# A change to a kernel

A Trainium2 kernel in Tile for eight cores. Each change is traced through the code before it is run; then its result is given, and at the end why.

## The inputs

From the reference program:

~~~python
kernel_name = 'mk_seq_postln_d1_jaxref_r8_d602ba'
_drawn_inputs = setup_float32
def setup_float32(seed: int=0):
    np.random.seed(seed)
    _w = jnp.asarray
    def _L0_attn_setup():
        import jax, jax.numpy as jnp
        import numpy as np
        DIM = 128
        N_HEADS = 16
        B, T = (2, 256)
        key = jax.random.key(0)
        ks = jax.random.split(key, 9)
        s = 1.0 / np.sqrt(DIM)
        return {'x': jax.random.normal(ks[0], (B, T, DIM), dtype=jnp.float32), 'Wq': jax.random.normal(ks[1], (DIM, DIM), dtype=jnp.float32) * s, 'bq': jnp.zeros((DIM,), dtype=jnp.float32), 'Wk': jax.random.normal(ks[2], (DIM, DIM), dtype=jnp.float32) * s, 'bk': jnp.zeros((DIM,), dtype=jnp.float32), 'Wv': jax.random.normal(ks[3], (DIM, DIM), dtype=jnp.float32) * s, 'bv': jnp.zeros((DIM,), dtype=jnp.float32), 'Wo': jax.random.normal(ks[4], (DIM, DIM), dtype=jnp.float32) * s, 'bo': jnp.zeros((DIM,), dtype=jnp.float32)}
    _L0_attn_in = _L0_attn_setup()
    def _L0_ffn_setup():
        import jax, jax.numpy as jnp
        import numpy as np
        B, S, D, E, F = (2, 128, 128, 14, 256)
        key = jax.random.key(0)
        k0, k1, k2, k3 = jax.random.split(key, 4)
        h = jax.random.normal(k0, (B, S, D), jnp.float32)
        gate_w = jax.random.normal(k1, (E, D), jnp.float32) * 0.02
        w1 = jax.random.normal(k2, (E, D, F), jnp.float32) * (1.0 / np.sqrt(D).astype(np.float32))
        b1 = jnp.zeros((E, F), jnp.float32)
        w2 = jax.random.normal(k3, (E, F, D), jnp.float32) * (1.0 / np.sqrt(F).astype(np.float32))
        b2 = jnp.zeros((E, D), jnp.float32)
        return {'h': h, 'gate_w': gate_w, 'w1': w1, 'b1': b1, 'w2': w2, 'b2': b2}
    _L0_ffn_in = _L0_ffn_setup()
    _d = {'L0_attn_x': _L0_attn_in['x'], 'L0_attn_Wq': _L0_attn_in['Wq'], 'L0_attn_bq': _L0_attn_in['bq'], 'L0_attn_Wk': _L0_attn_in['Wk'], 'L0_attn_bk': _L0_attn_in['bk'], 'L0_attn_Wv': _L0_attn_in['Wv'], 'L0_attn_bv': _L0_attn_in['bv'], 'L0_attn_Wo': _L0_attn_in['Wo'], 'L0_attn_bo': _L0_attn_in['bo'], 'L0_ffn_gate_w': _L0_ffn_in['gate_w'], 'L0_ffn_w1': _L0_ffn_in['w1'], 'L0_ffn_b1': _L0_ffn_in['b1'], 'L0_ffn_w2': _L0_ffn_in['w2'], 'L0_ffn_b2': _L0_ffn_in['b2']}
    _x0 = _d['L0_attn_x']
    _d['L0_attn_x'] = jax.random.normal(jax.random.fold_in(jax.random.key(0), 1), (8, 512, 128), dtype=_x0.dtype)
    del _x0
    return _d
def setup_float32(seed=0):
    import zlib
    import numpy as np
    out = dict(_drawn_inputs(seed))
    spreads = {'L0_attn_bq': (0.0, 0.63),
     'L0_attn_bk': (0.0, 0.8),
     'L0_attn_bv': (0.0, 0.1),
     'L0_attn_bo': (0.0, 0.1),
     'L0_ffn_b1': (0.0, 0.348),
     'L0_ffn_b2': (0.0, 0.1)}
    factors = {}
    for name, (base, spread) in spreads.items():
        noise = np.random.default_rng([zlib.crc32(name.encode()), seed]).standard_normal(out[name].shape)
        drawn = base * np.exp(spread * noise) if base else spread * noise
        out[name] = jnp.asarray(drawn.astype(out[name].dtype))
    for name, factor in factors.items():
        out[name] = (out[name] * factor).astype(out[name].dtype)
    return out
def setup_inputs():
    return {k: jnp.asarray(v).astype(jnp.bfloat16) for k, v in setup_float32(0).items()}
~~~

## The kernel

This version passes the check below.

~~~python
import math
import concourse.bass as bass
import concourse.tile as tile
import concourse.replica_groups as rg
from concourse import mybir
F32 = mybir.dt.float32
BF = mybir.dt.bfloat16
U32 = mybir.dt.uint32
I32 = mybir.dt.int32
ALU = mybir.AluOpType
ACTF = mybir.ActivationFunctionType
AX = mybir.AxisListType
PSUM = bass.MemoryType.PSUM
ENG = mybir.EngineType
D = 128
T = 512
H = 16
E = 14
F = 256
CQ = 20.0
CK = 8.5
SAFE = 1.0e31
SCALE = 1.0 / math.sqrt(float(D))
EPS = 1e-5
def input_shard_spec():
    return {"L0_attn_x": (("core_a", "core_b", "hbm"), None, None)}
def kernel(tc, ins, outs):
    nc = tc.nc
    out = outs[0]
    x_d = ins["L0_attn_x"]
    with (
        tc.tile_pool(name="const", bufs=1) as cp,
        tc.tile_pool(name="work", bufs=2) as wp,
        tc.tile_pool(name="pt", bufs=6) as ppool,
        tc.tile_pool(name="big", bufs=2, space=PSUM) as big,
        tc.tile_pool(name="small", bufs=2, space=PSUM) as small,
        tc.tile_pool(name="accp", bufs=2, space=PSUM) as accp,
        tc.tile_pool(name="dp", bufs=3, space=bass.MemoryType.DRAM) as dp,
        tc.tile_pool(name="hgp", bufs=7) as hgp,
    ):
        def c(shape, dt, name):
            return cp.tile(shape, dt, name=name)
        xq = c([128, 4, D], BF, "xq")
        wn = c([128, 4, D], BF, "wn")
        brow = c([128, 2, D], BF, "brow")
        xn = c([128, 4, D], BF, "xn")
        gn = c([128, D], BF, "gn")
        b2n = c([128, D], BF, "b2n")
        w1 = c([128, E, F], BF, "w1")
        w1l = c([128, E, F], BF, "w1l")
        w2 = c([128, E, 2, D], BF, "w2")
        bpad = c([128, 2, 2, 8, 16], BF, "bpad")
        wz = c([128, 512], BF, "wz")
        onesq = c([128, 128], BF, "onesq")
        warm = c([1, 2], F32, "warm")
        ident = c([128, 128], BF, "ident")
        wqp = c([128, 2, 2, 8, 16], BF, "wqp")
        hmask = c([128, 8, 128], BF, "hmask")
        va = c([128, 4, H, 9], BF, "va")
        mhalf = c([128, 1], F32, "mhalf")
        econ = c([128, 1], F32, "econ")
        epsc = c([128, 1], F32, "epsc")
        iota = c([128, E], F32, "iota")
        kT = c([128, 2, T], BF, "kT")
        qT = c([128, 2, T], BF, "qT")
        Qm = c([128, 4, H, 128], BF, "Qm")
        xT = c([128, 4, 128], BF, "xT")
        xTf = xT[:].rearrange("p b t -> p (b t)")
        wT = c([128, 2, 128], BF, "wT")
        gT = c([128, E], BF, "gT")
        bqk = c([128, 2], F32, "bqk")
        x1T = c([128, 2, 4, 128], BF, "x1T")
        x1 = c([128, 4, 128], F32, "x1")
        hl = c([128, 2, 4, 128], BF, "hl")
        wTt = c([128, 4, 128], BF, "wTt")
        web = c([128, 2, 128], BF, "web")
        wb = c([128, 3, E, 128], BF, "wb")
        wb3 = c([128, E, 128], BF, "wb3")
        good = c([1, 1], F32, "good")
        chk = c([128, 4, H], F32, "chk")
        ind = c([128, 2, 2, 1024], BF, "ind")
        goods = c([1, 8, 1], F32, "goods")
        least = c([1, 1], I32, "least")
        def load():
            nc.vector.memset(warm[:], 0.0)
            nc.vector.memset(bpad[:], 0.0)
            nc.vector.memset(bpad[0:1, 1, :, :, 8:10], 1.0)
            nc.vector.memset(bpad[0:1, 1, :, :, 10:14], 8.0)
            nc.vector.memset(bpad[0:1, 0, :, :, 10:14], -17.75)
            nc.gpsimd.memset(wz[:], 0.0)
            nc.gpsimd.memset(gn[:], 0.0)
            nc.gpsimd.memset(b2n[:], 0.0)
            nc.vector.memset(brow[:], 0.0)
            nc.scalar.activation(warm[:, 1:2], warm[:, 0:1], ACTF.Exp)
            sy = nc.sync
            sy.dma_start(out=xq[:], in_=x_d[0].rearrange("(p b) d -> p b d", b=4))
            sy.dma_start(out=wn[:, 1], in_=ins["L0_attn_Wk"][:, :])
            sy.dma_start(out=wn[:, 0], in_=ins["L0_attn_Wq"][:, :])
            for t, nm in enumerate(("L0_attn_bq", "L0_attn_bk")):
                sy.dma_start(out=bpad[0:1, t].rearrange("o g h i -> o (g h) i")[:, :, 0:8],
                             in_=ins[nm][:].rearrange("(o a i) -> o a i", o=1, i=8))
            sy.dma_start(out=wn[:, 2], in_=ins["L0_attn_Wv"][:, :])
            sy.dma_start(out=wn[:, 3], in_=ins["L0_attn_Wo"][:, :])
            sy.dma_start(out=brow[0:1, 0], in_=ins["L0_attn_bv"][:].unsqueeze(0))
            sy.dma_start(out=gn[0:E], in_=ins["L0_ffn_gate_w"][:, :])
            sy.dma_start(out=brow[0:1, 1], in_=ins["L0_attn_bo"][:].unsqueeze(0))
            for sp in range(2):
                sy.dma_start(out=xn[sp * 64:(sp + 1) * 64],
                             in_=x_d[0].rearrange("(b a s) d -> s a b d", b=4, s=2)[sp])
            sy.dma_start(
                out=w1l[:],
                in_=ins["L0_ffn_w1"][:, D - 1, :].unsqueeze(0).to_broadcast([128, E, F]),
            )
            sy.dma_start(out=w1[0:127], in_=ins["L0_ffn_w1"][:, 0:127, :].rearrange("e d f -> d e f"))
            sy.dma_start(out=w1[127:128], in_=ins["L0_ffn_b1"][:, :].unsqueeze(0))
            sy.dma_start(out=b2n[0:E], in_=ins["L0_ffn_b2"][:, :])
            sy.dma_start(out=w2[:], in_=ins["L0_ffn_w2"][:, :, :].rearrange("e (f h) d -> f e h d", h=2))
            nc.gpsimd.memset(ident[:], 0.0)
            nc.gpsimd.affine_select(
                out=ident[:], in_=ident[:], pattern=[[-1, 128]], compare_op=ALU.not_equal,
                fill=1.0, base=0, channel_multiplier=1)
            nc.vector.memset(wqp[:], 0.0)
            nc.vector.memset(onesq[:], 1.0)
            nc.vector.memset(hmask[:], 1.0)
            nc.gpsimd.affine_select(
                out=hmask[:], in_=hmask[:], pattern=[[-16, 8], [0, 128]], compare_op=ALU.is_ge,
                fill=0.0, base=0, channel_multiplier=1)
            nc.gpsimd.affine_select(
                out=hmask[:], in_=hmask[:], pattern=[[16, 8], [0, 128]], compare_op=ALU.is_ge,
                fill=0.0, base=15, channel_multiplier=-1)
            nc.vector.memset(va[:], 1.0)
            nc.vector.memset(epsc[:], EPS)
        tiles = [(0, 0, 0), (0, 0, 1), (1, 1, 0), (1, 0, 0), (1, 1, 1), (1, 0, 1)]
        for qb in (2, 3):
            for kb in ([0, 2, 1], [0, 3, 1, 2])[qb - 2]:
                for g in range(2):
                    tiles.append((qb, kb, g))
        sc, pt, av, nav = {}, {}, {}, {}
        def S(i):
            qb, kb, g = tiles[i]
            sc[i] = big.tile([128, 2, 512], F32, tag="b", name="sc")
            for hh in range(2):
                nc.tensor.matmul(
                    sc[i][:, hh], lhsT=kT[:, g, kb * 128:(kb + 1) * 128],
                    rhs=Qm[:, qb, g * 8 + hh * 4:g * 8 + hh * 4 + 4].rearrange("p h t -> p (h t)"),
                    start=True, stop=True)
        def X(i):
            qb, kb, g = tiles[i]
            pt[i] = ppool.tile([128, 8, 128], BF, tag="pt", name="pt")
            nc.scalar.activation(pt[i][:].rearrange("p h t -> p (h t)"),
                                 sc[i][:].rearrange("p a t -> p (a t)"), ACTF.Exp, scale=SCALE)
            if kb == qb:
                pv = pt[i][:].rearrange("p h (s a) -> p h s a", s=2)
                nc.gpsimd.affine_select(
                    out=pv, in_=pv, pattern=[[0, 8], [1, 2], [2, 64]], compare_op=ALU.is_ge,
                    fill=0.0, base=0, channel_multiplier=-1)
        def A(i):
            qb, kb, g = tiles[i]
            first = qb not in av
            nav[qb] = nav.get(qb, 0) + 1
            last = nav[qb] == 2 * qb + 2
            if first:
                av[qb] = accp.tile([128, H, 9], F32, tag="a", name=f"av{qb}")
            for h in range(8):
                nc.tensor.matmul(
                    av[qb][:, g * 8 + h], lhsT=pt[i][:, h], rhs=va[:, kb, g * 8 + h],
                    start=first and h == 0, stop=last and h == 7, skip_group_check=True)
        def ln_rs(r, tag):
            st = wp.tile([128, 6], F32, tag="st", name="st")
            mv = wp.tile([128, 2], F32, tag="mv", name="mv")
            nc.vector.bn_stats(st[:], r)
            nc.vector.bn_aggr(mv[:], st[:])
            rs = wp.tile([128, 1], F32, tag="rs", name="rs")
            nc.vector.tensor_scalar(rs[:], mv[:, 1:2], EPS, None, op0=ALU.add)
            nc.gpsimd.tensor_tensor(rs[:], rs[:], mhalf[:], op=ALU.pow)
            return mv, rs
        muls = []
        def fill():
            if muls:
                muls.pop(0)()
        def post(b, gap=(1, 1, 4, 1, 4), a=None):
            guard = a is None
            a = av[b] if guard else a
            rc = wp.tile([128, H], F32, tag="rc", name="rc")
            nc.vector.reciprocal(rc[:], a[:, :, 8])
            if guard and b < 3:
                nc.vector.tensor_tensor(chk[:, b], a[:, :, 8], rc[:], op=ALU.max)
            an = wp.tile([128, H, 8], BF, tag="an", name="an")
            nc.vector.tensor_tensor(an[:], a[:, :, 0:8], rc[:].unsqueeze(2).to_broadcast([128, H, 8]),
                                    op=ALU.mult)
            if guard and b == 3:
                nc.vector.tensor_tensor(chk[:, b], a[:, :, 8], rc[:], op=ALU.max)
            for _ in range(gap[0]):
                yield
            pat = small.tile([128, 128], BF, tag="s", name="pat")
            nc.tensor.transpose(pat[:], an[:].rearrange("p h i -> p (h i)"), ident[:])
            aT = wp.tile([128, 128], BF, tag="aT", name="aT")
            nc.vector.tensor_copy(aT[:], pat[:])
            for _ in range(gap[1]):
                yield
            po = small.tile([128, 128], F32, tag="s", name="po")
            nc.tensor.matmul(po[:], lhsT=onesq[:], rhs=brow[:, 1], start=True, stop=False)
            nc.tensor.matmul(po[:], lhsT=aT[:], rhs=wT[:, 1], start=False, stop=True)
            r = wp.tile([128, 128], F32, tag="r", name="r")
            nc.vector.tensor_tensor(r[:], po[:], xn[:, b], op=ALU.add)
            mv, rs = ln_rs(r[:], "a")
            if guard:
                fill()
            yield
            late = nc.gpsimd if guard and b == 3 else nc.vector
            late.tensor_scalar(x1[:, b], r[:], mv[:, 0:1], rs[:], op0=ALU.subtract, op1=ALU.mult)
            nc.vector.tensor_scalar(hl[:, 0, b, 0:127], r[:, 0:127], mv[:, 0:1], rs[:],
                                    op0=ALU.subtract, op1=ALU.mult)
            late.tensor_tensor(hl[:, 1, b], x1[:, b], hl[:, 0, b], op=ALU.subtract)
            for _ in range(gap[2] - 1):
                yield
            pxt = small.tile([128, 2, 128], BF, tag="s", name="pxt")
            for s in range(2):
                nc.tensor.transpose(pxt[:, s], hl[:, s, b], ident[:])
            nc.vector.tensor_copy(x1T[:, :, b], pxt[:])
            for _ in range(gap[3]):
                yield
            pl = small.tile([128, E], F32, tag="s", name="pl")
            for s in range(2):
                nc.tensor.matmul(pl[:], lhsT=x1T[:, s, b], rhs=gT[:], start=(s == 0), stop=(s == 1))
            lgt = wp.tile([128, E], F32, tag="lg", name="lg")
            lg = lgt[:]
            nc.vector.tensor_copy(lg, pl[:])
            m8 = wp.tile([128, 8], F32, tag="m8", name="m8")
            i8 = wp.tile([128, 8], U32, tag="i8", name="i8")
            nc.vector.max(m8[:], lg)
            u = wp.tile([128, 1], F32, tag="u", name="u")
            nc.vector.tensor_tensor(u[:], m8[:, 1:2], m8[:, 0:1], op=ALU.subtract)
            nc.gpsimd.tensor_tensor(u[:], econ[:], u[:], op=ALU.pow)
            nc.vector.max_index(i8[:], m8[:], lg)
            ix = wp.tile([128, 2], F32, tag="ix", name="ix")
            nc.vector.tensor_copy(ix[:], i8[:, 0:2])
            if guard:
                fill()
            yield
            dn = wp.tile([128, 1], F32, tag="dn", name="dn")
            nc.vector.tensor_scalar(dn[:], u[:], 1.0, 1e-10, op0=ALU.add, op1=ALU.max)
            nc.vector.reciprocal(dn[:], dn[:])
            slow = guard and b == 3
            if slow:
                yield
            wt = wp.tile([128, 2, E], F32, tag="wt", name="wt")
            nc.vector.tensor_scalar(wt[:, 0], iota[:], ix[:, 1:2], u[:], op0=ALU.is_equal, op1=ALU.mult)
            if slow:
                yield
            nc.vector.scalar_tensor_tensor(out=wt[:, 1], in0=iota[:], scalar=ix[:, 0:1], in1=wt[:, 0],
                                           op0=ALU.is_equal, op1=ALU.add)
            if slow:
                yield
            nc.vector.tensor_scalar(web[:, b % 2, 0:E], wt[:, 1], dn[:], None, op0=ALU.mult)
            for _ in range(gap[4] - 1):
                yield
            pwt = small.tile([128, 128], BF, tag="s", name="pwt")
            nc.tensor.transpose(pwt[:], web[:, b % 2], ident[:])
            nc.vector.tensor_copy(wTt[:, b], pwt[:])
            if b < 3:
                wd = dp.tile([E, 128], BF, tag="wd", name="wd")
                nc.sync.dma_start(out=wd[:], in_=wTt[0:E, b])
                nc.sync.dma_start(out=wb[:, b], in_=wd[:].unsqueeze(0).to_broadcast([128, E, 128]))
            yield
        def check():
            red = wp.tile([128, 1], F32, tag="red", name="red")
            okb = wp.tile([128, 1], BF, tag="okb", name="okb")
            for t in range(2):
                for j, (lim, op) in enumerate(((CQ, ALU.is_ge), (-CQ, ALU.is_le)) if t == 0 else
                                              ((CK, ALU.is_ge), (-CK, ALU.is_le))):
                    nc.vector.tensor_scalar(ind[:, t, j], (qT, kT)[t][:].rearrange("p g n -> p (g n)"), lim, None,
                                            op0=op)
                yield
            pnw = accp.tile([128, 512], F32, tag="a", name="pn")
            pn = pnw[:, 0:1]
            nc.tensor.matmul(pnw[:], lhsT=wz[:, 0:128], rhs=wz[:], start=True, stop=True)
            yield
            for j in range(32):
                nc.tensor.matmul(pn, lhsT=ind[:, j // 16, j // 8 % 2, j % 8 * 128:j % 8 * 128 + 128],
                                 rhs=onesq[:, 0:1], start=(j == 0), stop=(j == 31))
            yield
            nc.vector.tensor_reduce(red[:], chk[:].rearrange("p b h -> p (b h)"), axis=AX.X, op=ALU.max)
            yield
            nc.vector.tensor_scalar(red[:], red[:], SAFE, None, op0=ALU.is_le)
            yield
            nc.vector.scalar_tensor_tensor(out=okb[:], in0=pn, scalar=0.5, in1=red[:],
                                           op0=ALU.is_lt, op1=ALU.mult)
            yield
            pc = small.tile([1, 1], F32, tag="s", name="pc")
            nc.tensor.matmul(pc[:], lhsT=okb[:], rhs=onesq[:, 0:1], start=True, stop=True)
            nc.vector.tensor_copy(good[:], pc[:])
            yield
        def redo():
            ctr = wp.tile([128, 128], BF, tag="ctr", name="ctr")
            cv = ctr[:].rearrange("p (s a) -> p s a", s=2)
            nc.gpsimd.memset(ctr[:], 0.0)
            nc.gpsimd.affine_select(out=cv, in_=cv, pattern=[[1, 2], [2, 64]], compare_op=ALU.is_ge,
                                    fill=-1.0e30, base=0, channel_multiplier=-1)
            L = wp.tile([128, 1024], BF, tag="L", name="L")
            nc.vector.memset(L[:], 0.0)
            for t in range(2):
                for g in range(2):
                    pq = small.tile([128, 512], F32, tag="s", name="pq")
                    nc.tensor.matmul(pq[:], lhsT=wqp[:, t, g].rearrange("p h i -> p (h i)"), rhs=xTf[:, :],
                                     start=True, stop=False, skip_group_check=True)
                    for b in range(4):
                        nc.tensor.matmul(pq[:, b * 128:b * 128 + 128],
                                         lhsT=bpad[:, t, g].rearrange("p h i -> p (h i)"), rhs=onesq[:],
                                         start=False, stop=(b == 3), skip_group_check=True)
                    if t == 1:
                        nc.vector.tensor_copy(kT[:, g], pq[:])
                        continue
                    nc.vector.tensor_copy(qT[:, g].rearrange("p (b s a) -> p b s a", s=2, a=64),
                                          pq[:].rearrange("p (b a s) -> p b s a", s=2, a=64))
                    for b in range(4):
                        nc.vector.tensor_tensor(
                            Qm[:, b, g * 8:g * 8 + 8],
                            qT[:, g, b * 128:b * 128 + 128].unsqueeze(1).to_broadcast([128, 8, 128]),
                            hmask[:], op=ALU.mult)
            for qb in range(4):
                m = wp.tile([128, H], F32, tag="m", name="m")
                w = (qb + 1) * 128
                for h in range(H):
                    sp = small.tile([128, 512], F32, tag="s", name="sp")
                    nc.tensor.matmul(sp[:, 0:w], lhsT=Qm[:, qb, h], rhs=kT[:, h // 8, 0:w],
                                     start=True, stop=False, skip_group_check=True)
                    nc.tensor.matmul(sp[:, w - 128:w], lhsT=ctr[:], rhs=ident[:],
                                     start=False, stop=True, skip_group_check=True)
                    nc.vector.tensor_reduce(m[:, h:h + 1], sp[:, 0:w], axis=AX.X, op=ALU.max)
                nc.vector.tensor_scalar(m[:], m[:], -1.0, None, op0=ALU.mult)
                for g in range(2):
                    mg = m[:, g * 8:g * 8 + 8]
                    nc.vector.tensor_copy(L[:, 8:1024:144], mg)
                    nc.vector.tensor_tensor(L[:, 9:1024:144], mg, L[:, 8:1024:144], op=ALU.subtract)
                    for hh in range(2):
                        z = small.tile([128, 4, 128], F32, tag="s", name="z")
                        for i in range(4):
                            hl_ = hh * 4 + i
                            nc.tensor.matmul(z[:, i], lhsT=L[:, hl_ * 128:hl_ * 128 + 128], rhs=ident[:],
                                             start=(i == 0), stop=(i == 3), skip_group_check=True)
                        q = Qm[:, qb, g * 8 + hh * 4:g * 8 + hh * 4 + 4]
                        nc.vector.tensor_tensor(q, q, z[:], op=ALU.add)
                ra = accp.tile([128, H, 9], F32, tag="a", name="ra")
                for kb in range(qb + 1):
                    for g in range(2):
                        p_ = ppool.tile([128, 8, 128], BF, tag="pt", name="p_")
                        for hh in range(2):
                            s_ = small.tile([128, 512], F32, tag="s", name="s_")
                            nc.tensor.matmul(
                                s_[:], lhsT=kT[:, g, kb * 128:(kb + 1) * 128],
                                rhs=Qm[:, qb, g * 8 + hh * 4:g * 8 + hh * 4 + 4].rearrange("p h t -> p (h t)"),
                                start=True, stop=True)
                            nc.scalar.activation(p_[:, hh * 4:hh * 4 + 4].rearrange("p h t -> p (h t)"), s_[:],
                                                 ACTF.Exp, scale=SCALE)
                        if kb == qb:
                            pv = p_[:].rearrange("p h (s a) -> p h s a", s=2)
                            nc.gpsimd.affine_select(
                                out=pv, in_=pv, pattern=[[0, 8], [1, 2], [2, 64]], compare_op=ALU.is_ge,
                                fill=0.0, base=0, channel_multiplier=-1)
                        for h in range(8):
                            nc.tensor.matmul(
                                ra[:, g * 8 + h], lhsT=p_[:, h], rhs=va[:, kb, g * 8 + h],
                                start=(kb == 0 and g == 0 and h == 0), stop=(kb == qb and g == 1 and h == 7),
                                skip_group_check=True)
                yield qb, ra
        with tc.manual_schedule(engines={ENG.PE, ENG.Activation, ENG.SP, ENG.Pool}):
            load()
            psx = big.tile([128, 4, 128], BF, tag="b", name="psx")
            pwarm = accp.tile([128, 512], F32, tag="a", name="pwarm")
            def dummy(w):
                nc.tensor.matmul(pwarm[:, 0:w], lhsT=wz[:, 0:128], rhs=wz[:, 0:w], start=True, stop=True)
            for _ in range(3):
                dummy(384)
            for b in range(4):
                nc.tensor.transpose(psx[:, b], xq[:, b], ident[:])
            nc.vector.tensor_copy(xT[:, 0].rearrange("p (t b) -> p b t", b=4), psx[:, :, 0:32])
            psw = {}
            for i in (1, 0):
                psw[i] = small.tile([128, 128], BF, tag="s", name="psw")
                nc.tensor.transpose(psw[i][:], wn[:, i], ident[:])
            dummy(256)
            nc.scalar.copy(wqp[:, 1, :, :, 0:8], psw[1][:].rearrange("p (g h i) -> p g h i", g=2, h=8))
            nc.vector.tensor_copy(wqp[:, 0, :, :, 0:8], psw[0][:].rearrange("p (g h i) -> p g h i", g=2, h=8))
            nc.scalar.copy(xTf[:, 128:512].rearrange("p (t b) -> p b t", b=4), psx[:, :, 32:128])
            def wrow(t, g):
                return wqp[:, t, g].rearrange("p h i -> p (h i)")
            def brw(t, g):
                return bpad[:, t, g].rearrange("p h i -> p (h i)")
            ps0 = {}
            for t in (1, 0):
                ps0[t] = accp.tile([128, 2, 128], F32, tag="a", name="ps0")
                for g in range(2):
                    nc.tensor.matmul(ps0[t][:, g], lhsT=wrow(t, g), rhs=xT[:, 0], start=(g == 0), stop=False,
                                     skip_group_check=True)
            for t in (0, 1):
                for g in range(2):
                    nc.tensor.matmul(ps0[t][:, g], lhsT=brw(t, g), rhs=onesq[:], start=False, stop=True,
                                     skip_group_check=True)
            psb = small.tile([128, 2], F32, tag="s", name="psb")
            for k in range(2):
                nc.tensor.matmul(psb[:, k:k + 1], lhsT=brw(1, k),
                                 rhs=onesq[:, 0:1], start=(k == 0), stop=(k == 1), skip_group_check=True)
            nc.scalar.copy(kT[:, :, 0:128], ps0[1][:])
            def clipk(v):
                nc.vector.tensor_scalar(v, v, CK, -CK, op0=ALU.min, op1=ALU.max)
            nc.gpsimd.memset(mhalf[:], -0.5)
            nc.gpsimd.memset(econ[:], math.e)
            nc.gpsimd.memset(web[:], 0.0)
            nc.gpsimd.memset(hl[:, 0, :, 127:128], 1.0)
            nc.gpsimd.iota(iota[:], pattern=[[1, E]], base=0, channel_multiplier=0,
                           allow_small_or_imprecise_dtypes=True)
            nc.scalar.copy(bqk[:], psb[:])
            def mask(qb, g, h0, nh):
                nc.vector.tensor_tensor(
                    Qm[:, qb, g * 8 + h0:g * 8 + h0 + nh],
                    qT[:, g, qb * 128:qb * 128 + 128].unsqueeze(1).to_broadcast([128, nh, 128]),
                    hmask[:, h0:h0 + nh], op=ALU.mult)
            psk = {}
            def proj(t, g):
                psk[t, g] = small.tile([128, 384], F32, tag="s", name="ps")
                nc.tensor.matmul(psk[t, g][:], lhsT=wrow(t, g), rhs=xTf[:, 128:512], start=True, stop=(t == 1),
                                 skip_group_check=True)
                if t == 0:
                    nc.tensor.matmul(psk[t, g][:], lhsT=brw(t, g),
                                     rhs=onesq[:].unsqueeze(1).to_broadcast([128, 3, 128]),
                                     start=False, stop=True, skip_group_check=True)
            for g in range(2):
                nc.vector.tensor_scalar(qT[:, g, 0:128].rearrange("p (s a) -> p s a", s=2),
                                        ps0[0][:, g].rearrange("p (a s) -> p s a", s=2), CQ, -CQ,
                                        op0=ALU.min, op1=ALU.max)
                mask(0, g, 0, 4)
                if g == 0:
                    clipk(kT[:, :, 0:128])
                mask(0, g, 4, 4)
            for g in range(2):
                proj(1, g)
                nc.scalar.activation(kT[:, g, 128:512], psk[1, g][:], ACTF.Identity, bias=bqk[:, g:g + 1])
            S(0)
            proj(0, 0)
            S(1)
            proj(0, 1)
            psw2 = small.tile([128, 2, 128], BF, tag="s", name="psw2")
            for i in range(2):
                nc.tensor.transpose(psw2[:, i], wn[:, 2 + i], ident[:])
            for g in range(2):
                nc.vector.tensor_scalar(qT[:, g, 128:512].rearrange("p (b s a) -> p b s a", s=2, a=64),
                                        psk[0, g][:].rearrange("p (b a s) -> p b s a", s=2, a=64), CQ, -CQ,
                                        op0=ALU.min, op1=ALU.max)
                if g == 0:
                    clipk(kT[:, :, 128:256])
                mask(1, g, 0, 4)
                mask(1, g, 4, 4)
            clipk(kT[:, :, 256:512])
            X(0)
            X(1)
            S(2)
            nc.scalar.copy(wT[:], psw2[:])
            psv = accp.tile([128, 4, 128], F32, tag="a", name="psv")
            for b in range(4):
                nc.tensor.matmul(psv[:, b], lhsT=xT[:, b], rhs=wT[:, 0], start=(b == 0), stop=False,
                                 skip_group_check=True)
                nc.tensor.matmul(psv[:, b], lhsT=onesq[:], rhs=brow[:, 0], start=False, stop=(b == 3),
                                 skip_group_check=True)
            nc.vector.tensor_copy(va[:, :, :, 0:8], psv[:].rearrange("p b (h i) -> p b h i", h=H))
            posts = []
            n = len(tiles)
            avq = []
            clip = check()
            order = [1]
            def step():
                for p in list(posts)[::order[0]]:
                    with tc.high_priority():
                        done = next(p, "end") == "end"
                    if done:
                        posts.remove(p)
            sube = [0]
            subdep = []
            def w1sub():
                e = sube[0]
                if e < E:
                    sube[0] += 1
                    t = nc.vector.tensor_tensor(w1[0:127, e], w1[0:127, e], w1l[0:127, e], op=ALU.subtract)
                    tc.add_manual_dep(
                        t.ins, subdep[0].name,
                        mybir.DependencyInfo(mybir.DependencyClass.NoSync, mybir.DependencyReason.DATA),
                        reason="order")
            def runav(i):
                for d, j in sorted(avq):
                    if d > i:
                        break
                    avq.remove((d, j))
                    A(j)
                    qb = tiles[j][0]
                    if qb == 1 and not subdep:
                        subdep.append(gtc.ins)
                    if nav[qb] == 2 * qb + 2:
                        posts.append(post(qb, ((1, 1, 4, 1, 4), (1, 2, 4, 2, 4), (2, 1, 4, 1, 7), (1, 1, 6, 2, 2))[qb]))
            NP = E // 2
            chunks = [(qb, 1, e0, min(4, E - e0)) for qb in range(4) for e0 in range(0, E, 4)]
            N2 = len(chunks)
            hp, hg, y = {}, {}, {}
            def w1m(k):
                qb, nq, e0, ne = chunks[k]
                hp[k] = big.tile([128, 1024], F32, tag="b", name="hp")
                w = nq * 128
                for i in range(2 * ne):
                    e, fh = divmod(i, 2)
                    nc.tensor.matmul(hp[k][:, i * w:(i + 1) * w], lhsT=w1[:, e0 + e, fh:F:2],
                                     rhs=x1T[:, 0, qb:qb + nq].rearrange("p b t -> p (b t)"),
                                     start=(i * w % 512 == 0), stop=True, skip_group_check=True)
            def gelu(k):
                qb, nq, e0, ne = chunks[k]
                hg[k] = hgp.tile([128, 1024], BF, tag="hg", name="hg")
                w = 2 * ne * nq * 128
                nc.scalar.activation(hg[k][:, 0:w], hp[k][:, 0:w], ACTF.Gelu)
            def yinit(b):
                if True:
                    y[b] = accp.tile([128, 128], F32, tag="a", name="y")
                v = yv(b)
                nc.tensor.matmul(v, lhsT=wTt[:, b], rhs=b2n[:], start=True, stop=False, skip_group_check=True)
                for s in range(2):
                    nc.tensor.matmul(v, lhsT=ident[:], rhs=hl[:, s, b], start=False, stop=False,
                                     skip_group_check=True)
            def yv(b):
                return y[b][:]
            def bcast(k):
                qb, nq, e0, ne = chunks[k]
                wbp = small.tile([128, 4, 128], F32, tag="s", name="wbp")
                for e in range(ne):
                    nc.tensor.matmul(wbp[:, e], lhsT=ident[:, e0 + e:e0 + e + 1].to_broadcast([128, 128]),
                                     rhs=wTt[:, qb], start=(e == 0), stop=(e == ne - 1), skip_group_check=True)
                yield
                nc.scalar.copy(wb3[:, e0:e0 + ne], wbp[:, 0:ne])
                yield
            def mul(k):
                qb, nq, e0, ne = chunks[k]
                v = hg[k][:, 0:ne * 256].rearrange("p (e f t) -> p e f t", e=ne, f=2)
                nc.vector.tensor_tensor(
                    v, v, (wb3[:, e0:e0 + ne] if qb == 3 else wb[:, qb, e0:e0 + ne]).unsqueeze(2).to_broadcast(
                        [128, ne, 2, 128]), op=ALU.mult)
            def w2m(k):
                qb, nq, e0, ne = chunks[k]
                w = nq * 128
                for q in range(nq):
                    for i in range(2 * ne):
                        e, fh = divmod(i, 2)
                        nc.tensor.matmul(
                            yv(qb),
                            lhsT=hg[k][:, i * w + q * 128:i * w + (q + 1) * 128], rhs=w2[:, e0 + e, fh],
                            start=False,
                            stop=(fh == 1 and e0 + e == E - 1), skip_group_check=True)
            def fin(b, o, act):
                r = wp.tile([128, 128], F32, tag="r2", name="r2")
                nc.vector.tensor_scalar(r[:], yv(b), -100.0, 100.0, op0=ALU.max, op1=ALU.min)
                late = nc.vector if act else nc.gpsimd
                late.tensor_tensor(r[:], r[:], x1[:, b], op=ALU.add)
                yield
                st = wp.tile([128, 6], F32, tag="st", name="st")
                mv = wp.tile([128, 2], F32, tag="mv", name="mv")
                nc.vector.bn_stats(st[:], r[:])
                yield
                nc.vector.bn_aggr(mv[:], st[:])
                yield
                rs = wp.tile([128, 1], F32, tag="rs", name="rs")
                if not act:
                    nc.vector.tensor_scalar(rs[:], mv[:, 1:2], EPS, None, op0=ALU.add)
                    nc.gpsimd.tensor_tensor(rs[:], rs[:], mhalf[:], op=ALU.pow)
                else:
                    nc.scalar.activation(rs[:], mv[:, 1:2], ACTF.Sqrt, bias=epsc[:])
                    nc.vector.reciprocal(rs[:], rs[:])
                yield
                late.tensor_scalar(o, r[:], mv[:, 0:1], rs[:], op0=ALU.subtract, op1=ALU.mult)
            for i in range(n):
                if i == n - 1:
                    w1m(0)
                step()
                if i >= 2:
                    X(i)
                if 2 < i + 2 < n:
                    S(i + 2)
                if i == 0:
                    psg = small.tile([128, 128], BF, tag="s", name="psg")
                    nc.tensor.transpose(psg[:], gn[:], ident[:])
                    gtc = nc.vector.tensor_copy(gT[:], psg[:, 0:E])
                if i < 4:
                    mask(2 + i // 2, i % 2, 0, 8)
                if i in (5, 6):
                    next(clip)
                avq.append((i + (3 if tiles[i][0] == tiles[i][1] else 1), i))
                runav(i)
                if i >= 6:
                    w1sub()
        with tc.manual_schedule(engines={ENG.DVE, ENG.PE, ENG.Activation, ENG.SP, ENG.Pool}):
            ob = [c([128, 128], BF, f"ob{b}") for b in range(4)]
            runav(99)
            step()
            w1m(1)
            next(clip)
            bc = []
            fins = []
            order[0] = -1
            for k in range(N2 + 1):
                if k < N2:
                    gelu(k)
                    if bc:
                        next(bc.pop())
                if k == N2:
                    nc.scalar.activation(warm[:, 1:2], warm[:, 0:1], ACTF.Sqrt)
                if k == 0:
                    step()
                if k < 2:
                    muls.append(lambda k=k: mul(k))
                elif k > 2:
                    muls.append(lambda k=k: mul(k - 1))
                for f in fins:
                    next(f, None)
                while k > 3 and muls:
                    fill()
                def down():
                    for j in range(N2):
                        if min(j + 2, max(j + 1, 14)) == k:
                            if j % 4 == 0:
                                yinit(j // 4)
                            w2m(j)
                if k == 13:
                    down()
                if k + 2 < N2:
                    w1m(k + 2)
                step()
                if 7 <= k < 11:
                    bc.append(bcast(k + 5))
                    next(bc[-1])
                while muls:
                    fill()
                if k != 13:
                    down()
                step()
                if k in (0, 2, 3, 4, 6):
                    next(clip)
                if k in (6, 10, 13):
                    fins.append(fin(k // 4 - 1, ob[k // 4 - 1][:], False))
                for f in fins:
                    next(f, None)
            for f in fins:
                for _ in f:
                    pass
            for _ in fin(3, ob[3][:], True):
                pass
        every = [c([64, 7, 2, 128], BF, f"every{h}") for h in range(4)]
        def send(cc, h, o):
            for arm in tc.SwitchCoreId([ENG.Pool, ENG.SP], n=128):
                base = arm.logical - arm.logical % 8
                rank = arm.logical % 8
                phys = [rg.logical_to_physical_core_id(base + k, 0) for k in range(8)]
                masks = [rg.get_dma_mask_from_physical(phys[k], phys[0]) for k in range(8)]
                if rank != 0:
                    peer = rg.CoreAddress.from_physical(phys[0])
                    for sp in range(2):
                        cc.remote_dma(every[h][:, rank - 1, sp], o[sp * 64:(sp + 1) * 64],
                                      remote_sem=cc.sems[h], pid=peer.pnc, routing_id=peer.rid,
                                      dma_engine_mask=masks[rank])
                else:
                    if h == 0:
                        cc.wait_entry_barrier(synchronizes=[every[0][:]])
                    for sp in range(2):
                        nc.sync.dma_start(
                            out=out[0, h * 128:h * 128 + 128, :].rearrange("(a s) d -> s a d", s=2)[sp],
                            in_=o[sp * 64:(sp + 1) * 64])
                    cc.wait_inc(cc.sems[h], 2 * sum(bin(m).count("1") for m in masks[1:]),
                                acquire=[every[h][:]])
                    nc.sync.dma_start(
                        out=out[1:8, h * 128:h * 128 + 128, :].rearrange("r (a s) d -> a r (s d)", s=2),
                        in_=every[h][:].rearrange("a r s d -> a r (s d)"))
        group = [list(range(8))]
        with tc.collective(replica_groups=group, shared_outs=[e[:] for e in every] + [goods[:]], sems=5) as cc:
            inc = cc.remote_dma_broadcast_einops(goods[:], good[:], remote_sem=cc.sems[4], repeat="R p f -> S p R f")
            for h, o in enumerate(ob):
                send(cc, h, o)
            cc.wait_inc(cc.sems[4], inc, acquire=[goods[:]])
        nc.vector.tensor_reduce(least[:], goods[:].rearrange("o r f -> o (r f)"), axis=AX.X, op=ALU.min)
        ok = nc.values_load(least[0:1, 0:1])
        with tc.If(ok < 128, preferred_fallthrough_block=False):
            for qb, ra in redo():
                for _ in post(qb, a=ra[:]):
                    pass
            for k in range(N2):
                w1m(k)
                gelu(k)
                if k >= 12:
                    for _ in bcast(k):
                        pass
                mul(k)
                if k % 4 == 0:
                    yinit(k // 4)
                w2m(k)
                if k % 4 == 3:
                    for _ in fin(k // 4, ob[k // 4][:], False):
                        pass
            with tc.collective(replica_groups=group, shared_outs=[e[:] for e in every], sems=4) as cc:
                for h, o in enumerate(ob):
                    send(cc, h, o)
~~~

## The check

Each version is built for the chip and then run in the instruction-level simulator with its race detector on. The run must end, and the outputs must be finite and agree with the reference within bounds. A version can fail by a data race, a semaphore race, a deadlock, NaN or inf, wrong values, a read of memory that it has not written, or a refusal by the build. The simulator fills memory that was never written with NaN and refuses most reads of bytes that still belong to an earlier tile. Tile gives a tile its slot at its first write; tiles of one tag take their slots in the order in which the code first writes them, while other ready work may be reordered; a deadlock over slots is found when the kernel is built.

## Change 1, to the kernel above

~~~diff
--- before.py
+++ after.py
@@ -177,7 +177,7 @@
         muls = []
         def fill():
             if muls:
-                muls.pop(0)()
+                mul(muls.pop(0))
         def post(b, gap=(1, 1, 4, 1, 4), a=None):
             guard = a is None
             a = av[b] if guard else a
@@ -242,6 +242,8 @@
             nc.vector.tensor_scalar(dn[:], u[:], 1.0, 1e-10, op0=ALU.add, op1=ALU.max)
             nc.vector.reciprocal(dn[:], dn[:])
             slow = guard and b == 3
+            if guard and b == 2:
+                fill()
             if slow:
                 yield
             wt = wp.tile([128, 2, E], F32, tag="wt", name="wt")
@@ -495,7 +497,7 @@
                     if qb == 1 and not subdep:
                         subdep.append(gtc.ins)
                     if nav[qb] == 2 * qb + 2:
-                        posts.append(post(qb, ((1, 1, 4, 1, 4), (1, 2, 4, 2, 4), (2, 1, 4, 1, 7), (1, 1, 6, 2, 2))[qb]))
+                        posts.append(post(qb, ((1, 1, 4, 1, 4), (1, 2, 4, 2, 4), (2, 1, 4, 1, 7), (1, 1, 6, 2, 4))[qb]))
             NP = E // 2
             chunks = [(qb, 1, e0, min(4, E - e0)) for qb in range(4) for e0 in range(0, E, 4)]
             N2 = len(chunks)
@@ -598,25 +600,30 @@
             w1m(1)
             next(clip)
             bc = []
+            nxt = 0
+            gelu(0)
             fins = []
             order[0] = -1
             for k in range(N2 + 1):
-                if k < N2:
-                    gelu(k)
+                if k + 1 < N2:
+                    gelu(k + 1)
                     if bc:
                         next(bc.pop())
                 if k == N2:
                     nc.scalar.activation(warm[:, 1:2], warm[:, 0:1], ACTF.Sqrt)
                 if k == 0:
                     step()
-                if k < 2:
-                    muls.append(lambda k=k: mul(k))
-                elif k > 2:
-                    muls.append(lambda k=k: mul(k - 1))
-                for f in fins:
-                    next(f, None)
-                while k > 3 and muls:
+                while nxt <= min(N2 - 1, 1 if k == 0 else k if k < 10 else k - 1):
+                    muls.append(nxt)
+                    nxt += 1
+                if k < 13:
+                    for f in fins:
+                        next(f, None)
+                while k > 9 and muls:
                     fill()
+                if k >= 13:
+                    for f in fins:
+                        next(f, None)
                 def down():
                     for j in range(N2):
                         if min(j + 2, max(j + 1, 14)) == k:
@@ -631,7 +638,7 @@
                 if 7 <= k < 11:
                     bc.append(bcast(k + 5))
                     next(bc[-1])
-                while muls:
+                while muls and muls[0] < k:
                     fill()
                 if k != 13:
                     down()
~~~

### Trace

1. The hunks in order:
 - `fill` now pops an integer and calls `mul` on it.
 - `post` gains a `fill()` for `b == 2` after the reciprocal of `dn`. It touches `hg`, `wb` and the DVE queue.
 - `post(3)`'s gap becomes `(1, 1, 6, 2, 4)`, where its last entry was 2. It moves `web[:, 1]` → `pwt` (tag `s`) → `wTt[:, 3]`.
 - `gelu(0)` moves before the loop and the loop issues `gelu(k + 1)`. This touches `hp` (tag `b`, 2 slots) and `hg` (tag `hg`, 7 slots).
 - `nxt` chooses when a `mul` is queued, and the advance of `fins` moves behind the fills for k >= 13.
 - The second drain stops at `muls[0] < k`.

2. Is `mul` bound when `fill` runs? `fill` is a closure over kernel locals. `def mul(k)` is executed before the tile loop, while `muls` is first appended to in the second block. Earlier `fill()` calls see an empty list. Closed by `if muls:`.

3. `hp` slots. `w1m(0)` is issued at `i == n - 1` and `w1m(1)` after `runav(99)`, then `gelu(0)`. In trip 0, `gelu(1)` reads hp[1], then `w1m(2)` takes the slot of hp[0], whose reader `gelu(0)` is already issued. Middle trip 7: `gelu(8)` reads hp[8], written in trip 6; `w1m(9)` takes the slot of hp[7], read by `gelu(7)` in trip 6. Last: `gelu(15)` in trip 14 reads hp[15] from trip 13. Nothing on PE waits for something issued behind it on Activation.

4. `hg` slots. `w2m(j)` runs in trip `min(j + 2, max(j + 1, 14))`: j=0 in trip 2, j=11 in trip 13, j=12 and 13 in trip 14, 14 in 15, 15 in 16. When `gelu(k + 1)` is issued, chunks up to k-3 have been consumed, so k-2 to k+1 are live. That is four of 7 slots.

5. Does each `mul` lie between its `gelu` and its `w2m`? Trip 0 queues 0 and 1; trip 1 none; trips 2 to 9 queue k; trip 10 none; trips 11 to 16 queue k-1. `gelu(k)` is issued in trip k-1, and `gelu(1)` before the append in trip 0. For k <= 9 the drain clears everything below k, so k-2 is scaled before `w2m(k-2)`. At k=10 `while k > 9 and muls` clears 9. mul(11) is drained in trip 12 before the early `down()` of 13; mul(13), mul(14) and mul(15) are drained in trips 14, 15 and 16 before `down()`. The order holds.

6. Are the weights there for each `mul`? `post(0)` is appended at i=4 and starts at i=5; its segment with the `wb` DMA follows 1+1+1+3+1+1+3 = 11 yields, so the 12th advance, i=16. `post(1)` is appended at i=7: 13 yields, 14th advance. i=8 to 19 give 12, the step after `runav(99)` the 13th, and `if k == 0: step()` the 14th. `post(2)` is appended at i=12: i=13 to 19 give 7, then 8 and, at the first step of trip 0, 9. Its DMA follows 2+1+1+3+1+1+6 = 15 yields, so advance 16, in trip 3; mul(8) comes no earlier than trip 8. The new `fill()` runs in advance 10, after `w1m(2)` in trip 0, and pops 0, whose `wb[:, 0]` was issued at i=16. All in order.

7. Now `post(3)`. Is `wTt[:, 3]` still written before its first read? Tile 19 is due at 20, so the last A of qb 3 runs in `runav(99)` and `post(3)` is appended there. Advance 1 is the `step()` right after. Trip 0 has three steps: advances 2, 3, 4. Every later trip has two: 2k+3 after `w1m`, and 2k+4 at the end. Trip 7 thus holds 17 and 18.

8. Yields of `post(3)` before `nc.vector.tensor_copy(wTt[:, b], pwt[:])`: gap[0] 1, gap[1] 1, after `ln_rs` 1, `gap[2] - 1` 5, gap[3] 2, after `ix` 1, the three `if slow: yield` 3, `gap[4] - 1` now 3. The sum is 17, so the copy is emitted in advance 18, the end of trip 7. With the former gap of 2 the sum was 15 and advance 16 was the end of trip 6.

9. The first reader: `if 7 <= k < 11: bc.append(bcast(k + 5))` followed by `next(bc[-1])`. In trip 7 this emits `bcast(12)`, with `qb` 3, whose matmuls take `rhs=wTt[:, qb]`. The line stands after the first `step()` (advance 17) and before the last `step()` (advance 18). So the read of `wTt[:, 3]` precedes its only write in this pass.

10. Could anything else have put data there? `wTt` is a `const` tile with its own name. The code writes it only as `wTt[:, b]` in `post`; no memset names it, and b = 0, 1, 2 fill the other three blocks. The later `redo` path comes after all this. Could Tile put the write first? Dependencies follow the order of tracing: the matmul comes first, so the later copy becomes a write after a read. `tc.high_priority()` does not turn that around, and PE has a manual schedule in which the broadcast stands before the `pwt` transpose.

11. Consequence: all 512 columns of `wbp` for chunk 12 contract unwritten bytes over the 128 partitions. `nc.scalar.copy(wb3[:, e0:e0 + ne], ...)` in trip 8 carries them on, and mul(12) in trip 13 uses them. Chunks 13 to 15 are broadcast in trips 8 to 10, after the write, so only chunk 12 is hit.

12. Remaining places. x1T[:, :, 3] is written after 8 yields, advance 9, trip 3, before `w1m(12)` in trip 10. `yinit(3)` in trip 14 reads a written `wTt`. Moving the advance of `fins` only changes the DVE and Pool order around the muls; `fin(2)` is created in trip 13 after `w2m(11)`. These close.

13. Weighing: slots, mul order and the new fill hold. The delay of `post(3)` by two steps puts the write of `wTt[:, 3]` behind the broadcast in trip 7, on every schedule. The forecast is a read of never-written SBUF; the NaN it supplies would also spread to the last 128-row block, but the unwritten read comes first.

Verdict before the run: it reads memory that it has not written, or goes out of bounds (chance of passing: 4 in 100).

### Result

The version read memory that it had not written, or went out of bounds.

~~~text
concourse.bass_interp.WorkerFailure: Worker process crashed during simulation: 1 (exit code 1), 2 (exit code 1), 3 (exit code 1), 4 (exit code 1), 5 (exit code 1), 6 (exit code 1), 7 (exit code 1), 8 (exit code 1)
Worker 1 raised RuntimeError: Attempt to read data for sbuf tensor wTt_148 (id: 37) accessed memory that's uninitialized
(The other workers' errors are in this exception's `raised`, and on stderr.)
~~~

## Trying a fix

Steps 7 to 10 already found this fault: `wTt` in the message is the tile whose block 3 `bcast(12)` reads in trip 7, between advances 17 and 18 of `post(3)`. The last gap entry, 4, must shrink so that the copy falls in advance 17 or earlier.

~~~diff
--- before.py
+++ after.py
@@ -498,5 +498,5 @@
                         subdep.append(gtc.ins)
                     if nav[qb] == 2 * qb + 2:
-                        posts.append(post(qb, ((1, 1, 4, 1, 4), (1, 2, 4, 2, 4), (2, 1, 4, 1, 7), (1, 1, 6, 2, 4))[qb]))
+                        posts.append(post(qb, ((1, 1, 4, 1, 4), (1, 2, 4, 2, 4), (2, 1, 4, 1, 7), (1, 1, 6, 2, 3))[qb]))
             NP = E // 2
             chunks = [(qb, 1, e0, min(4, E - e0)) for qb in range(4) for e0 in range(0, E, 4)]
~~~

With 3 there are 16 yields before the copy, so it is emitted in advance 17, the first step of trip 7, ahead of `bcast(12)`. The broadcast then waits for a DVE copy with no later PE work before it, and `pwt` and `wbp` take the two `s` slots in turn. `web[:, 1]` is written in advance 15. The shifted `mul` calls and the `hg` slots stay in order when recounted; a fault hidden there is the remaining risk. Chance of passing: 93 in 100.

The patched version passed the check.

The pass confirms that 16 yields put the `wTt[:, 3]` copy ahead of `bcast(12)`; the patched version was not run on a chip. The patch cures the fault and gives up one of the two steps of delay; no run tested the other hunks alone. The cause's "must shrink" is too strong: by the code, emitting `bcast(12)` after the last `step()` of trip 7 would also order write before read (not run).

## Why change 1 failed

Tile takes its dependencies from the order in which the code issues the instructions. A read traced before the only write of its bytes gets no producer, and the later write merely waits for it. In this pass `nc.vector.tensor_copy(wTt[:, b], pwt[:])` is the only source of block 3. Before the change a gap of 2 put that copy in advance 16, at the end of trip 6.

By the code a chip would be harmed too: `wb3[:, e0:e0 + ne]` for experts 0 to 3 of block 3 would be made from leftover SBUF bytes and scale `hg[12]` (not run).

The trace in hindsight. Steps 8 and 9 decided it.

Step 6 is false in "pops 0". In trip 0's second `step()` the list is walked backwards, since `order[0] = -1`. `post(3)` is then in its advance 3, and its own `fill()` after `ln_rs` takes 0. The new `fill()` of `post(2)`, in advance 10, takes 1. Both chunks use `wb[:, 0]`, and `gelu(1)` is already issued, so the conclusion holds.

The pass of the patched version settles for the simulator the doubts on `hp`, `hg` and the order of the muls, which that version keeps.

To carry over. When a generator's yield count is lengthened, number its advances against every `step()` and check that each buffer it writes is still written before the fixed trip that reads it; here one yield either side of the broadcast in trip 7 decided the case.
